# A change to a kernel

A Trainium2 kernel in Tile. Each change is traced through the code before it is run; then its result is given, and at the end why.

## The inputs

The reference program's inputs, by name, type and shape:

~~~text
x: float32 [8, 256, 320]
ctx_2048: float32 [8, 256, 512]
fside_S_0: float32 [256]
L0_xattn_Wq: float32 [320, 320]
L0_xattn_Wk: float32 [320, 512]
L0_xattn_Wv: float32 [320, 512]
L0_xattn_Wk_ip: float32 [320, 512]
L0_xattn_Wv_ip: float32 [320, 512]
L0_xattn_Wo: float32 [320, 320]
L0_xattn_bo: float32 [320]
L1_xattn_W_q: float32 [320, 320]
L1_xattn_W_k: float32 [512, 320]
L1_xattn_W_v: float32 [512, 320]
L1_xattn_W_k_ip: float32 [512, 320]
L1_xattn_W_v_ip: float32 [512, 320]
L1_xattn_W_out: float32 [320, 320]
L1_xattn_b_out: float32 [320]
~~~

## The kernel

This version passes the check below.

~~~python
from contextlib import ExitStack
import concourse.bass as bass
import concourse.tile as tile
from concourse import mybir
from concourse.masks import make_identity
from concourse._compat import with_exitstack
F32 = mybir.dt.float32
AF = mybir.ActivationFunctionType
ALU = mybir.AluOpType
AX = mybir.AxisListType
P = 128
B, S, C = 8, 256, 320
T, E = 256, 512
H, D = 20, 16
NE = E // P
CH = (0, 128, 192)
NC = len(CH)
QUADS = [(m, [8 * m + 2 * j + i for j in range(4)], i) for m in range(2) for i in range(2)]
QUADS += [(2, [16, 18, 17, 19], 2)]
NQ = len(QUADS)
NH = S // P
NPAIR = H // 2
HP = P // 2
QP = P // 4
TXT0 = 77
TXT1 = 252
NIP = T - TXT1
TC1 = TXT1 // 2
SCALE = 0.25
SEM_SCALE = 0.5
EPS2 = 1e-24
WV = D + NIP
W1 = WV + TC1
W2 = WV + TXT1
SHIFT = NQ + 1
@with_exitstack
def kernel_body(
    ctx: ExitStack,
    tc: tile.TileContext,
    x: bass.AP,
    xT: bass.AP,
    enc: bass.AP,
    encT: bass.AP,
    mask: bass.AP,
    WqT: bass.AP,
    WkT: bass.AP,
    WvT: bass.AP,
    WkipT: bass.AP,
    WvipT: bass.AP,
    WoT: bass.AP,
    bo: bass.AP,
    Wq1: bass.AP,
    Wk1: bass.AP,
    Wv1: bass.AP,
    Wkip1: bass.AP,
    Wvip1: bass.AP,
    Wo1: bass.AP,
    bo1: bass.AP,
    out: bass.AP,
):
    nc = tc.nc
    ET = mybir.EngineType
    ctx.enter_context(
        tc.manual_schedule(engines={ET.PE, ET.DVE, ET.Activation, ET.Pool})
    )
    const = ctx.enter_context(tc.tile_pool(name="const", bufs=1))
    io = ctx.enter_context(tc.tile_pool(name="io", bufs=2))
    bp = ctx.enter_context(tc.tile_pool(name="bp", bufs=2))
    work = ctx.enter_context(tc.tile_pool(name="work", bufs=3))
    small = ctx.enter_context(tc.tile_pool(name="small", bufs=2))
    PS = bass.MemoryType.PSUM
    ps_sc = ctx.enter_context(tc.tile_pool(name="ps_sc", bufs=1, space=PS))
    ps_mm = ctx.enter_context(tc.tile_pool(name="ps_mm", bufs=2, space=PS))
    ps_y = ctx.enter_context(tc.tile_pool(name="ps_y", bufs=2, space=PS))
    def mm_tile(name):
        return ps_mm.tile([P, 512], F32, tag="mm", name=name)
    def bc(ap, shape):
        return ap.to_broadcast(shape)
    def twice(*ts):
        for t in ts:
            nc.gpsimd.tensor_copy(t[:, :, C:], t[:, :, C - HP : C])
    def new_c(name, again=0):
        t = const.tile([P, NC, C + again], F32, tag=name, name=name)
        nc.gpsimd.memset(t[0:64, 2, :], 0.0)
        return t
    def new_e(name, pool=const, tag=None, again=0):
        return pool.tile([P, NE, C + again], F32, tag=tag or name, name=name)
    def load_c(t, w, eng):
        eng.dma_start(out=t[:, 0:2, 0:C], in_=w[0:256, :].rearrange("(m p) c -> p m c", p=P))
        eng.dma_start(out=t[64:128, 2, 0:C], in_=w[256:320, :])
    def load_e(t, w, eng):
        n = min(C, t.shape[2])
        eng.dma_start(out=t[:, :, 0:n], in_=w[:, 0:n].rearrange("(k p) c -> p k c", p=P))
    def load_tail(t, w, eng):
        eng.dma_start(
            out=t[:, :, C:], in_=w[:, C - HP :].rearrange("(k p) c -> p k c", p=P)
        )
    def load_xT(b, eng):
        t = io.tile([P, NC, S], F32, tag="xT", name=f"xT_{b}", bufs=1)
        eng.dma_start(out=t[:, 0:2, :], in_=xT[b, 0:256, :].rearrange("(m p) s -> p m s", p=P))
        eng.dma_start(out=t[:, 2, :], in_=xT[b, CH[2] :, :])
        bat[b]["xT"] = t
    def load_encT(b, eng):
        t = io.tile([P, NE, T], F32, tag="encT", name=f"encT_{b}")
        eng.dma_start(out=t, in_=encT[b].rearrange("(k p) t -> p k t", p=P))
        bat[b]["encT"] = t
    def load_resid(b):
        r = bat[b]
        r["x"] = io.tile([P, NH, C], F32, tag="x", name=f"x_{b}", bufs=1)
        nc.sync.dma_start(out=r["x"], in_=x[b].rearrange("(n p) c -> p n c", p=P))
        for half in range(NH):
            nc.gpsimd.tensor_tensor(r["x"][:, half, :], r["x"][:, half, :], bo_b, ALU.add)
    bat = [{} for _ in range(B)]
    load_xT(0, nc.sync)
    load_encT(0, nc.sync)
    wq, wq1 = new_c("wq", HP), new_c("wq1", HP)
    wo, wo1 = new_c("wo"), new_c("wo1")
    wk, wkip = new_e("wk", again=HP), new_e("wkip", again=HP)
    wk1 = const.tile([P, NE, C - HP], F32, tag="wk1", name="wk1")
    wv, wvip, wv1 = new_e("wv"), new_e("wvip"), new_e("wv1", again=NIP)
    wkip1, wvip1 = new_e("wkip1", bp, "gv0", HP), new_e("wvip1", bp, "gv1")
    bo_b = const.tile([P, C], F32, tag="bo_b", name="bo_b")
    bo1_b = const.tile([P, C], F32, tag="bo1_b", name="bo1_b")
    load_c(wq, WqT, nc.scalar)
    load_e(wk, WkT, nc.scalar)
    load_e(wkip, WkipT, nc.scalar)
    load_tail(wk, Wk1, nc.scalar)
    load_tail(wkip, Wk1, nc.scalar)
    load_e(wv, WvT, nc.scalar)
    load_e(wvip, WvipT, nc.scalar)
    ident = const.tile([P, P], F32, tag="ident", name="ident")
    make_identity(nc, ident)
    def band(t, parts, n, step):
        nc.gpsimd.memset(t, 1.0)
        nc.gpsimd.affine_select(
            out=t, in_=t, compare_op=ALU.is_ge, fill=0.0, base=0,
            pattern=[[-step, n]], channel_multiplier=1,
        )
        nc.gpsimd.affine_select(
            out=t, in_=t, compare_op=ALU.is_ge, fill=0.0, base=step - 1,
            pattern=[[step, n]], channel_multiplier=-1,
        )
    head_m = const.tile([P, 8], F32, tag="head_m", name="head_m")
    band(head_m, P, 8, D)
    quad_m = const.tile([P, 3], F32, tag="quad_m", name="quad_m")
    nc.vector.tensor_reduce(
        quad_m[:, 0:2], head_m.rearrange("p (j i) -> p i j", i=2), AX.X, ALU.add
    )
    nc.vector.tensor_tensor(quad_m[:, 2:3], head_m[:, 0:1], head_m[:, 2:3], ALU.add)
    for j in (5, 7):
        nc.vector.tensor_tensor(quad_m[:, 2:3], quad_m[:, 2:3], head_m[:, j : j + 1], ALU.add)
    tok_m = const.tile([P, 2], F32, tag="tok_m", name="tok_m")
    nc.gpsimd.memset(tok_m, 1.0)
    nc.gpsimd.affine_select(
        out=tok_m[:, 0:1], in_=tok_m[:, 0:1], compare_op=ALU.is_ge, fill=0.0,
        base=TXT0 - 1, pattern=[[0, 1]], channel_multiplier=-1,
    )
    nc.gpsimd.affine_select(
        out=tok_m[:, 1:2], in_=tok_m[:, 1:2], compare_op=ALU.is_ge, fill=0.0,
        base=-TXT0, pattern=[[0, 1]], channel_multiplier=1,
    )
    hn_m = const.tile([H * NIP, H], F32, tag="hn_m", name="hn_m")
    band(hn_m, H * NIP, H, NIP)
    def columns(w, k, m):
        return w[:, k, m * P : (m + 1) * P]
    twice(wq)
    NB = B * NIP
    ipnT = const.tile([P, NE, NB], F32, tag="ipnT", name="ipnT")
    kipA = const.tile([P, NC, NB], F32, tag="kipA", name="kipA")
    vipA = const.tile([NB, C], F32, tag="vipA", name="vipA")
    ip = {}
    def ip_squares(_):
        ip["n"] = work.tile([NB, E], F32, tag="et1", name="ip_n", bufs=2)
        ip["rn"] = small.tile([NB, 1], F32, tag="ip_rn", name="ip_rn", bufs=1)
        nc.vector.tensor_tensor_reduce(
            ip["n"], ip_sb, ip_sb, op0=ALU.mult, op1=ALU.add,
            scale=1.0, scalar=0.0, accum_out=ip["rn"],
        )
        nc.vector.tensor_scalar_max(ip["rn"], ip["rn"], EPS2)
    def ip_norm(_):
        nc.scalar.activation(ip["rn"], ip["rn"], AF.Sqrt)
        nc.vector.reciprocal(ip["rn"], ip["rn"])
        nc.vector.tensor_scalar_mul(ip["n"], ip_sb, ip["rn"])
    def ip_T(_):
        ip["T"] = work.tile([P, NE, NB], F32, tag="aT", name="ipT", bufs=2)
        ps = mm_tile("ps_ipT")
        for i, src in enumerate((ip_sb, ip["n"])):
            for k in range(NE):
                nc.tensor.transpose(
                    ps[:, (i * NE + k) * NB : (i * NE + k + 1) * NB],
                    src[:, k * P : (k + 1) * P],
                    ident[:NB, :NB],
                )
        for i, dst in enumerate((ip["T"], ipnT)):
            nc.vector.tensor_copy(
                dst.rearrange("p k n -> p (k n)"), ps[:, i * NE * NB : (i + 1) * NE * NB]
            )
    def ip_k(m):
        ps = mm_tile(f"ps_kip_{m}")
        for k in range(NE):
            nc.tensor.matmul(
                ps[:, :NB],
                columns(wkip1, k, m),
                ip["T"][:, k, :],
                start=(k == 0),
                stop=(k == NE - 1),
            )
        nc.vector.tensor_copy(kipA[:, m, :], ps[:, :NB])
    def ip_v(_):
        ps = mm_tile("ps_vip")
        project_rows(ps[:NB, :C], lambda k: ip["T"][:, k, :], wvip1)
        nc.vector.tensor_copy(vipA, ps[:NB, :C])
    def project_q(dst, src, w, ms, name):
        ps = mm_tile(f"{name}_{ms[0]}")
        for n, m in enumerate(ms):
            for i in range(NC):
                nc.tensor.matmul(
                    ps[:, n * S : (n + 1) * S],
                    columns(w, i, m),
                    src[:, i, :],
                    start=(i == 0),
                    stop=(i == NC - 1),
                )
        nc.scalar.mul(
            dst[:, ms[0] : ms[-1] + 1, :].rearrange("p m s -> p (m s)"),
            ps[:, : len(ms) * S],
            SCALE,
        )
    def project_k(parts, m, name):
        ps = mm_tile(f"{name}_{m}")
        for w, t0, t1, rhs in parts:
            for k in range(NE):
                nc.tensor.matmul(
                    ps[:, t0:t1],
                    columns(w, k, m),
                    rhs(k),
                    start=(k == 0),
                    stop=(k == NE - 1),
                )
        return ps
    def project_rows(ps, lhsT, w):
        for k in range(NE):
            nc.tensor.matmul(ps, lhsT(k), w[:, k, :], start=(k == 0), stop=(k == NE - 1))
    def transposed(src, dst, name):
        ps = mm_tile(f"{name}_ps")
        for m, c0 in enumerate(CH):
            nc.tensor.transpose(ps[:, m * P : (m + 1) * P], src[:, c0 : c0 + P], ident)
        nc.vector.tensor_copy(dst, ps[:, : NC * P].rearrange("p (m s) -> p m s", m=NC))
    def project_out(aT, w, resid, dst, name):
        ps = mm_tile(f"{name}_o")
        for m in range(NC):
            nc.tensor.matmul(
                ps[:, :C], aT[:, m, :], w[:, m, :], start=(m == 0), stop=(m == NC - 1)
            )
        nc.vector.tensor_tensor(dst, ps[:, :C], resid, ALU.add)
    def attn_T(attn, name):
        aT = work.tile([P, NC, P], F32, tag="aT", name=f"{name}_aT", bufs=2)
        transposed(attn, aT, f"{name}_aT")
        return aT
    def masked_q(qT, u, name):
        m, _, i = QUADS[u]
        qz = work.tile([P, S], F32, tag="qz", name=f"{name}_qz", bufs=2)
        nc.gpsimd.tensor_scalar_mul(qz, qT[:, m, :], quad_m[:, i : i + 1])
        return qz
    def scores(qz, kT, u, name):
        sc = [ps_sc.tile([P, NH, T], F32, tag=f"sc{j}", name=f"{name}_{j}") for j in range(4)]
        for half in range(NH):
            for j in range(4):
                rows = slice(j * QP, (j + 1) * QP)
                nc.tensor.matmul(
                    sc[j][:, half, :],
                    qz[rows, half * P : (half + 1) * P],
                    kT(j)[rows, :],
                    start=True,
                    stop=True,
                )
        return sc
    def unit(layer, b, g, sc, home):
        name = f"{layer}_{b}_{g}"
        nmx = (P, 2, NH, 2) if layer == 0 else (P, 2, NH)
        def pairs(pool, shape, tag, bufs):
            return [
                pool.tile(list(shape), F32, tag=tag, name=f"{tag}_{name}_{x}", bufs=bufs)
                for x in range(2)
            ]
        return {
            "b": b,
            "g": g,
            "sc": sc,
            "nmx": pairs(small, nmx, f"nmx{layer}", 4),
            "e": pairs(work, (P, 2, NH, T), f"e{home}", 2 + home),
            "et": pairs(work, (P, 2, 2, NH, P), f"et{home}", 2),
        }
    def transposed_probs(u, j, tn, t0, copy=None):
        x, i = divmod(j, 2)
        ps = u["sc"][j][:tn].rearrange("p n t -> p (n t)")
        v = ps.rearrange("p (c n s) -> p c n s", c=2, n=NH)
        for c in range(2):
            for half in range(NH):
                nc.tensor.transpose(
                    v[:, c, half, :],
                    u["e"][x][:, i, half, t0 + c * tn : t0 + (c + 1) * tn],
                    ident,
                )
        copy = copy or (nc.vector.tensor_copy if j < 3 else nc.scalar.copy)
        copy(u["et"][x][:tn, i].rearrange("p c n s -> p (c n s)"), ps)
    q0 = const.tile([P, NC, S], F32, tag="q0", name="q0")
    k0 = const.tile([P, NC, T], F32, tag="k0", name="k0")
    v0 = [const.tile([P, 2, H, 2, D], F32, tag=f"v0_{i}", name=f"v0_{i}") for i in range(2)]
    for t in v0:
        nc.gpsimd.memset(t[:, 1, :, 0, :], 0.0)
    q1 = const.tile([P, NC, S], F32, tag="q1", name="q1")
    W_K1 = T + TC1 + NIP
    k1 = const.tile([P, 2, W_K1], F32, tag="k1", name="k1")
    k1c = [const.tile([P, W_K1], F32, tag=f"k1c_{i}", name=f"k1c_{i}") for i in range(2)]
    def l0_q(b, ms):
        project_q(q0, bat[b]["xT"], wq, ms, f"q0_{b}")
    kt = const.tile([P, NC, TXT0], F32, tag="kt", name="kt")
    def load_texts(b):
        t = io.tile([P, NE, 2, TXT0], F32, tag="texts", name=f"texts_{b}", bufs=1)
        for i in range(2):
            nc.sync.dma_start(
                out=t[:, :, i, :],
                in_=encT[b + 1 - i].rearrange("(k p) t -> p k t", p=P)[:, :, :TXT0],
            )
        bat[b]["texts"] = t
    def l0_k(b, m):
        encT_b = bat[b]["encT"]
        two, kept = b >= 2 and b % 2 == 0, b >= 2 and b % 2 == 1
        ip = lambda k: encT_b[:, k, TXT0:T]
        if two:
            t0 = TXT0
            text = bat[b]["texts"]
            parts = [
                (wk, 0, 2 * TXT0, lambda k: text[:, k, :, :].rearrange("p i t -> p (i t)")),
                (wkip, 2 * TXT0, TXT0 + T, ip),
            ]
        elif kept:
            t0 = -TXT0
            parts = [(wkip, 0, T - TXT0, ip)]
        else:
            t0 = 0
            parts = [(wk, 0, TXT0, lambda k: encT_b[:, k, :TXT0]), (wkip, TXT0, T, ip)]
        ps = project_k(parts, m, f"k0_{b}")
        first = TXT0 if kept else 0
        low, high, kc = slice(0, HP), slice(HP, P), k1c[b % 2]
        if m < 2:
            nc.scalar.copy(k0[:, m, first:T], ps[:, t0 + first : t0 + T])
            if kept:
                nc.gpsimd.tensor_copy(k0[:, m, :TXT0], kt[:, m, :])
        else:
            for rows in (low, high):
                nc.scalar.copy(k0[rows, m, first:T], ps[low, t0 + first : t0 + T])
                if kept:
                    nc.scalar.copy(k0[rows, m, :TXT0], kt[low, m, :])
            for rows in (low, high):
                nc.scalar.copy(kc[rows, NIP + first : T], ps[high, t0 + first : t0 + TXT1])
                if kept:
                    nc.scalar.copy(kc[rows, NIP : NIP + TXT0], kt[high, m, :])
        if two:
            nc.scalar.copy(kt[:, m, :], ps[:, :TXT0])
    def l0_v(b, i):
        ps = mm_tile(f"v0_{b}_{i}")
        cols = slice(0, P) if i < 2 else slice(P, T)
        project_rows(ps[:, :C], lambda k: bat[b]["encT"][:, k, cols], wv if i == 0 else wvip)
        v = ps[:, :C].rearrange("p (h d) -> p h d", d=D)
        if i < 2:
            nc.scalar.mul(v0[b % 2][:, 0, :, i, :], v, tok_m[:, i : i + 1])
        else:
            nc.scalar.copy(v0[b % 2][:, 1, :, 1, :], v)
    SPAN0 = ((0, TXT0), (TXT0, T))
    def l0_begin(b, g):
        u = unit(0, b, g, scores(qz[0], lambda j: k0[:, QUADS[g][0], :], g, f"sc0_{b}_{g}"), 0)
        u["den"] = small.tile([P, NH, 4, 2], F32, tag="den0", name=f"den0_{b}_{g}")
        return u
    def l0_max(u, x):
        for j in range(2):
            for a, (t0, t1) in enumerate(SPAN0):
                nc.vector.tensor_reduce(
                    u["nmx"][x][:, j, :, a],
                    u["sc"][2 * x + j][:, :, t0:t1],
                    AX.X,
                    ALU.max,
                    negate=True,
                )
    def l0_exp(u, x):
        for j in range(2):
            for half in range(NH):
                for a, (t0, t1) in enumerate(SPAN0):
                    nc.scalar.activation(
                        u["e"][x][:, j, half, t0:t1],
                        u["sc"][2 * x + j][:, half, t0:t1],
                        AF.Exp,
                        bias=u["nmx"][x][:, j, half, a : a + 1],
                        accum_out=u["den"][:, half, 2 * x + j, a : a + 1],
                    )
    def l0_transposed(u, j):
        transposed_probs(u, j, P, 0)
    def l0_values(u):
        name = f"{u['b']}_{u['g']}"
        o = ps_y.tile([P, S], F32, tag="y", name=f"oT_{name}")
        heads = QUADS[u["g"]][1]
        for c in range(2):
            for j, h in enumerate(heads):
                nc.tensor.matmul(
                    o[j * QP : (j + 1) * QP, :],
                    v0[u["b"] % 2][:, c, h, :, :].rearrange("p a d -> p (a d)"),
                    u["et"][j // 2][:, j % 2, c, :, :].rearrange("p n s -> p (n s)"),
                    start=(c == 0),
                    stop=(c == 1),
                )
        u["rden"] = small.tile([P, NH, 4, 2], F32, tag="rden0", name=f"rden0_{name}")
        nc.vector.reciprocal(u["rden"], u["den"])
        u["o"] = work.tile([P, S], F32, tag="oT", name=f"oT_sb_{name}", bufs=1)
        nc.scalar.copy(u["o"], o)
    def l0_attn(u):
        r = bat[u["b"]]
        m, _, i = QUADS[u["g"]]
        name = f"{u['b']}_{u['g']}"
        if u["g"] == 0:
            r["attn"] = work.tile([P, NH, C], F32, tag="attn0", name=f"attn0_{name}", bufs=1)
        ps = ps_y.tile([P, S], F32, tag="y", name=f"o0_{name}")
        for half in range(NH):
            nc.tensor.transpose(
                ps[:, half * P : (half + 1) * P], u["o"][:, half * P : (half + 1) * P], ident
            )
        rden = u["rden"]
        o = work.tile([P, NH, 4, 2, D], F32, tag="o0", name=f"o0_sb_{name}", bufs=1)
        nc.vector.tensor_tensor(
            o.rearrange("p n j a d -> p (n j a) d"),
            ps.rearrange("p (x d) -> p x d", d=D),
            bc(rden.rearrange("p n j a -> p (n j a)").unsqueeze(2), [P, NH * 8, D]),
            ALU.mult,
        )
        for half in range(NH):
            at = r["attn"][:, half, m * P : min(m * P + P, C)].rearrange(
                "p (j i d) -> p i j d", i=2, d=D
            )
            nc.gpsimd.tensor_tensor(
                at[:, i] if m < 2 else at,
                o[:, half, :, 0, :] if m < 2 else o[:, half, :, 0, :].rearrange("p (i j) d -> p i j d", i=2),
                o[:, half, :, 1, :] if m < 2 else o[:, half, :, 1, :].rearrange("p (i j) d -> p i j d", i=2),
                ALU.add,
            )
    def l0_attn_T(b, half):
        r = bat[b]
        r["aT", half] = attn_T(r["attn"][:, half, :], f"p0_{b}_{half}")
    def l0_out(b, half):
        r = bat[b]
        if half == 0:
            r["x1"] = bp.tile([P, NH, C], F32, tag="x1", name=f"x1_{b}")
        project_out(
            r["aT", half], wo, r["x"][:, half, :], r["x1"][:, half, :], f"p0_{b}_{half}"
        )
    def l1_kip(b, m, k):
        for c0 in (0, T + TC1):
            nc.gpsimd.tensor_copy(k[:, c0 : c0 + NIP], kipA[:, m, b * NIP : (b + 1) * NIP])
    def l1_k(b, m):
        encT_b = bat[b]["encT"]
        ps = project_k([(wk1, 0, TXT1, lambda k: encT_b[:, k, :TXT1])], m, f"k1_{b}")
        nc.scalar.copy(k1[:, m, NIP:T], ps[:, :TXT1])
        nc.scalar.copy(k1[:, m, T : T + TC1], ps[:, :TC1])
        l1_kip(b, m, k1[:, m, :])
        if m == 0:
            kc = k1c[b % 2]
            nc.gpsimd.tensor_copy(kc[:, T : T + TC1], kc[:, NIP : NIP + TC1])
            l1_kip(b, 2, kc)
    def l1_ip(b):
        nc.gpsimd.tensor_copy(wv1[:, :, C:], ipnT[:, :, b * NIP : (b + 1) * NIP])
    def l1_gram(b, c):
        r = bat[b]
        encT_b = r["encT"]
        if c == 0:
            r["gv"] = [
                bp.tile([TC1, NPAIR, w + 2 * WV], F32, tag=f"gv{i}", name=f"gv{i}_{b}")
                for i, w in enumerate((3 * TC1, TC1))
            ]
        gv = r["gv"][c]
        ps = mm_tile(f"g{c}_{b}")
        n = TXT1 - c * TC1
        for k in range(NE):
            nc.tensor.matmul(
                ps[:TC1, :n],
                encT_b[:, k, c * TC1 : (c + 1) * TC1],
                encT_b[:, k, c * TC1 : TXT1],
                start=(k == 0),
                stop=(k == NE - 1),
            )
        blocks = ((TC1, 2.0), (0, 1.0), (TC1, 2.0)) if c == 0 else ((0, 1.0),)
        for i, (t0, f) in enumerate(blocks):
            nc.scalar.mul(
                gv[:, 0, WV + i * TC1 : WV + (i + 1) * TC1], ps[:TC1, t0 : t0 + TC1], f
            )
        n = len(blocks) * TC1
        nc.gpsimd.tensor_copy(
            gv[:, 1:, WV : WV + n],
            bc(gv[:, 0, WV : WV + n].unsqueeze(1), [TC1, NPAIR - 1, n]),
        )
    def l1_v(b, c):
        r = bat[b]
        encT_b, gv = r["encT"], r["gv"][c]
        ps = mm_tile(f"v1_{b}_{c}")
        project_rows(
            ps[:TC1, : C + NIP], lambda k: encT_b[:, k, c * TC1 : (c + 1) * TC1], wv1
        )
        v = ps[:TC1, :C].rearrange("p (g a d) -> p g a d", a=2, d=D)
        for a, c0 in enumerate((0, gv.shape[2] - WV)):
            nc.scalar.copy(gv[:, :, c0 : c0 + D], v[:, :, a, :])
            nc.scalar.copy(
                gv[:, :, c0 + D : c0 + WV],
                bc(ps[:TC1, C : C + NIP].unsqueeze(1), [TC1, NPAIR, NIP]),
            )
    def l1_image(b):
        r = bat[b]
        rows = work.tile([H * NIP, C], F32, tag="attn1", name=f"vip_rows_{b}", bufs=3)
        for n in range(NIP):
            nc.sync.dma_start(
                out=rows[n : H * NIP : NIP, :],
                in_=bc(vipA[b * NIP + n : b * NIP + n + 1, :].unsqueeze(1), [1, H, C]),
            )
        r["vip"] = bp.tile([H * NIP, H, D], F32, tag="vip", name=f"vip_{b}", bufs=1)
        nc.gpsimd.tensor_tensor(
            r["vip"],
            rows.rearrange("p (h d) -> p h d", d=D),
            bc(hn_m.unsqueeze(2), [H * NIP, H, D]),
            ALU.mult,
        )
    def l1_xT(b):
        r = bat[b]
        r["x1T"] = io.tile([P, NC, S], F32, tag="xT", name=f"x1T_{b}", bufs=1)
        for half in range(NH):
            cols = slice(half * P, (half + 1) * P)
            transposed(r["x1"][:, half, :], r["x1T"][:, :, cols], f"x1T_{b}_{half}")
        for half in range(NH):
            nc.gpsimd.tensor_tensor(r["x1"][:, half, :], r["x1"][:, half, :], bo1_b, ALU.add)
    def l1_q(b, ms):
        project_q(q1, bat[b]["x1T"], wq1, ms, f"q1_{b}")
    def is_odd(u):
        return [QUADS[u][1][2 * x] % 2 for x in range(2)]
    def l1_begin(b, g, home):
        r = bat[b]
        if g == 0:
            r["den1"] = small.tile([P, NH, H], F32, tag="den1", name=f"den1_{b}")
            r["n2"] = small.tile([P, NH, H], F32, tag="n2", name=f"n2_{b}")
            r["num1"] = bp.tile([P, NH, H, WV], F32, tag="num1", name=f"num1_{b}")
            r["aip"] = bp.tile([P, NH, H, NIP], F32, tag="aip", name=f"aip_{b}")
        odd = is_odd(g)
        m = QUADS[g][0]
        k = k1[:, m, :] if m < 2 else k1c[b % 2]
        keys = (k[:, W_K1 - T :], k[:, :T])
        u = unit(1, b, g, scores(qz[1], lambda j: keys[odd[j // 2]], g, f"sc1_{b}_{g}"), home)
        u["t0"] = [NIP * o for o in odd]
        return u
    def l1_image_scores(u, x, j, copy):
        h, sc = QUADS[u["g"]][1][2 * x + j], u["sc"][2 * x + j]
        ip = 0 if u["t0"][x] else TXT1
        copy(bat[u["b"]]["aip"][:, :, h, :], sc[:, :, ip : ip + NIP])
    def l1_max(u, x, image=True):
        t0 = u["t0"][x]
        for j in range(2):
            nc.vector.tensor_reduce(
                u["nmx"][x][:, j, :],
                u["sc"][2 * x + j][:, :, t0 : t0 + TXT1],
                AX.X,
                ALU.max,
                negate=True,
            )
            if image:
                l1_image_scores(u, x, j, nc.vector.tensor_copy)
    def l1_exp(u, x):
        t0 = u["t0"][x]
        for j in range(2):
            h = QUADS[u["g"]][1][2 * x + j]
            for half in range(NH):
                nc.scalar.activation(
                    u["e"][x][:, j, half, t0 : t0 + TXT1],
                    u["sc"][2 * x + j][:, half, t0 : t0 + TXT1],
                    AF.Exp,
                    bias=u["nmx"][x][:, j, half : half + 1],
                    accum_out=bat[u["b"]]["den1"][:, half, h : h + 1],
                )
    def l1_transposed(u, j, copy=None):
        transposed_probs(u, j, TC1, u["t0"][j // 2], copy)
    def l1_values(u, j, halves=range(NH), copy=nc.vector.tensor_copy):
        r = bat[u["b"]]
        h = QUADS[u["g"]][1][j]
        g, odd = divmod(h, 2)
        et, gv, t0 = u["et"][j // 2][:TC1, j % 2], r["gv"], u["t0"][j // 2]
        full, part, into = slice(0, W2), slice(0, W1), slice(0, W1)
        v0, g0 = 0, WV
        if odd:
            full, part, into = slice(W1, W1 + W2), slice(WV, WV + W1), slice(TC1, W2)
            v0, g0 = TXT1, 0
        for half in halves:
            y = ps_y.tile([P, W2], F32, tag="y", name=f"y_{u['b']}_{half}_{h}")
            nc.tensor.matmul(
                y, et[:, 1 - odd, half, :], gv[0][:, g, full], start=True, stop=False
            )
            nc.tensor.matmul(
                y[:, into], et[:, odd, half, :], gv[1][:, g, part], start=False, stop=True
            )
            e = u["e"][j // 2][:, j % 2, half, t0 : t0 + TXT1]
            nc.vector.tensor_tensor_reduce(
                e, y[:, g0 : g0 + TXT1], e, op0=ALU.mult, op1=ALU.add,
                scale=1.0, scalar=0.0, accum_out=r["n2"][:, half, h : h + 1],
            )
            copy(r["num1"][:, half, h, :], y[:, v0 : v0 + WV])
    ALL = slice(0, H)
    def by_head(r, name, b):
        if name not in r:
            r[name] = small.tile([P, NH, H], F32, tag=name, name=f"{name}_{b}", bufs=1)
        return r[name]
    def by_n(t):
        n = t.shape[2]
        return bc(t.unsqueeze(3), [P, NH, n, NIP])
    def l1_den(b, hs=ALL):
        r = bat[b]
        den = r["den1"][:, :, hs]
        nc.vector.reciprocal(by_head(r, "rden1", b)[:, :, hs], den)
        nc.vector.tensor_tensor(by_head(r, "nrm", b)[:, :, hs], den, den, ALU.mult)
    def l1_norm(b, hs=ALL):
        r = bat[b]
        n2 = r["n2"][:, :, hs]
        nrm = by_head(r, "nrm", b)[:, :, hs]
        nc.vector.scalar_tensor_tensor(nrm, nrm, EPS2, n2, ALU.mult, ALU.max)
        nc.scalar.activation(nrm, nrm, AF.Sqrt, scale=1.0 / SEM_SCALE**2)
        one = small.tile([P, 1], F32, tag="one", name=f"one_{b}", bufs=1)
        nc.scalar.activation(one, msk[:, 0:1], AF.Exp)
    def l1_fused(b, hs=ALL, eng=nc.gpsimd):
        r = bat[b]
        nrm = r["nrm"][:, :, hs]
        nc.vector.reciprocal(nrm, nrm)
        if "fus" not in r:
            r["fus"] = small.tile([P, NH, H, NIP], F32, tag="fus", name=f"fus_{b}", bufs=1)
        fus = r["fus"][:, :, hs, :]
        eng.tensor_tensor(fus, r["num1"][:, :, hs, D:], by_n(nrm), ALU.mult)
        eng.tensor_tensor(fus, fus, r["aip"][:, :, hs, :], ALU.add)
    def l1_fused_exp(b, hs=ALL, eng=nc.gpsimd):
        r = bat[b]
        fus, mx = r["fus"][:, :, hs, :], by_head(r, "mx", b)[:, :, hs]
        nc.vector.tensor_reduce(mx, fus, AX.X, ALU.max)
        eng.tensor_tensor(fus, fus, by_n(mx), ALU.subtract)
        f2 = fus.rearrange("p n h k -> p n (h k)")
        nc.scalar.activation(f2, f2, AF.Exp)
    def l1_probs(b, hs=ALL, eng=nc.gpsimd):
        r = bat[b]
        fus, g = r["fus"][:, :, hs, :], by_head(r, "gip", b)
        nc.vector.tensor_reduce(g[:, :, hs], fus, AX.X, ALU.add)
        nc.vector.reciprocal(g[:, :, hs], g[:, :, hs])
        for half in range(NH):
            eng.tensor_scalar_mul(g[:, half, hs], g[:, half, hs], msk[:, half : half + 1])
        eng.tensor_tensor(fus, fus, by_n(g[:, :, hs]), ALU.mult)
    def l1_text(b, hs=ALL):
        r = bat[b]
        if "attn1" not in r:
            r["attn1"] = [
                work.tile([P, C], F32, tag="attn1", name=f"attn1_{b}_{half}", bufs=3)
                for half in range(NH)
            ]
        for half in range(NH):
            nc.gpsimd.tensor_tensor(
                r["attn1"][half].rearrange("p (h d) -> p h d", d=D)[:, hs, :],
                r["num1"][:, half, hs, 0:D],
                bc(r["rden1"][:, half, hs].unsqueeze(2), [P, hs.stop - hs.start, D]),
                ALU.mult,
            )
    def l1_probs_T(b, hs=ALL, ps=None):
        r = bat[b]
        rows = hs.stop * NIP
        if ps is None:
            ps = mm_tile(f"pT_{b}")
        for half in range(NH):
            nc.tensor.transpose(
                ps[:rows, half * P : (half + 1) * P],
                r["fus"][:, half, : hs.stop, :].rearrange("p h k -> p (h k)"),
                ident,
            )
        if "pT" not in r:
            r["pT"] = small.tile([H * NIP, NH * P], F32, tag="pT", name=f"pT_sb_{b}", bufs=1)
        nc.vector.tensor_copy(r["pT"][:rows], ps[:rows, : NH * P])
    def l1_attn(b):
        r = bat[b]
        o = []
        for half in range(NH):
            o.append(mm_tile(f"ipo_{b}_{half}")[:, :C])
            nc.tensor.matmul(
                o[half],
                r["pT"][:, half * P : (half + 1) * P],
                r["vip"].rearrange("p h d -> p (h d)"),
                start=True,
                stop=True,
            )
        for half in range(NH):
            attn = r["attn1"][half]
            nc.vector.tensor_tensor(attn, attn, o[half], ALU.add)
    def l1_attn_T(b, half):
        r = bat[b]
        r["aT1", half] = attn_T(r["attn1"][half], f"p1_{b}_{half}")
    def l1_out(b, half):
        r = bat[b]
        osb = work.tile([P, C], F32, tag="attn1", name=f"osb_{b}_{half}", bufs=3)
        project_out(r["aT1", half], wo1, r["x1"][:, half, :], osb, f"p1_{b}_{half}")
        nc.sync.dma_start(out=out[b, half * P : (half + 1) * P, :], in_=osb)
    def l1_end(b, u):
        r = bat[b]
        first, last = slice(0, 16), slice(16, H)
        def tile(j, name):
            return ps_sc.tile([P, NH * S], F32, tag=f"sc{j}", name=f"end_{name}")
        def values(j, half):
            l1_values(u, j, (half,), nc.scalar.copy)
        def chunk(t, m):
            return t[:, CH[m] : CH[m] + P]
        def text(ps, ms):
            for i, m in enumerate(ms):
                for half in range(NH):
                    c0 = i * S + half * P
                    nc.tensor.matmul(
                        ps[:, c0 : c0 + P], chunk(r["attn1"][half], m), ident,
                        start=i == half == 0, stop=False,
                    )
        def image(ps, ms, hs):
            rows = hs.stop * NIP
            vip = r["vip"].rearrange("p h d -> p (h d)")[:rows]
            for i, m in enumerate(ms):
                nc.tensor.matmul(
                    ps[:, i * S : (i + 1) * S], chunk(vip, m), r["pT"][:rows],
                    start=False, stop=m == ms[-1],
                )
        def keep(ps, ms):
            n = len(ms)
            v = ps[:, : n * S].rearrange("p (m n s) -> p m n s", m=n, n=NH)
            for half, copy in enumerate((nc.vector.tensor_copy, nc.scalar.copy)):
                copy(aT[half][:, ms[0] : ms[0] + n, :], v[:, :, half, :])
        def project(half, m):
            nc.tensor.matmul(
                o[half][:, :C], aT[half][:, m, :], wo1[:, m, :], start=(m == 0), stop=(m == 2)
            )
        aT = [
            work.tile([P, NC, P], F32, tag="aT", name=f"end_aT_{half}", bufs=2)
            for half in range(NH)
        ]
        o = [tile(2 + half, f"o_{half}") for half in range(NH)]
        l1_den(b)
        l1_norm(b, first)
        values(0, 0)
        l1_text(b, first)
        values(0, 1)
        l1_fused(b, first)
        values(1, 0)
        values(1, 1)
        l1_fused_exp(b, first)
        sums = tile(0, "aT")
        text(sums, (0, 1))
        values(2, 0)
        values(2, 1)
        l1_probs(b, first)
        values(3, 0)
        values(3, 1)
        l1_norm(b, last)
        l1_text(b, last)
        l1_probs_T(b, first, tile(1, "pT"))
        l1_fused(b, last, nc.vector)
        l1_fused_exp(b, last, nc.vector)
        image(sums, (0, 1), first)
        keep(sums, (0, 1))
        sums = mm_tile("end_aT2")
        text(sums, (2,))
        l1_probs(b, last, nc.vector)
        project(0, 0)
        project(0, 1)
        project(1, 0)
        l1_probs_T(b, last, tile(1, "pT2"))
        project(1, 1)
        image(sums, (2,), last)
        keep(sums, (2,))
        for half, eng in enumerate((nc.sync, nc.scalar)):
            project(half, 2)
            osb = work.tile([P, C], F32, tag="attn1", name=f"osb_{b}_{half}", bufs=3)
            nc.vector.tensor_tensor(osb, o[half][:, :C], r["x1"][:, half, :], ALU.add)
            eng.dma_start(out=out[b, half * P : (half + 1) * P, :], in_=osb)
    msk = const.tile([P, NH], F32, tag="msk", name="msk")
    ip_sb = bp.tile([NB, E], F32, tag="num1", name="ip_sb")
    def load_late():
        load_e(wk1, Wk1, nc.gpsimd)
        load_e(wkip1, Wkip1, nc.gpsimd)
        load_e(wvip1, Wvip1, nc.gpsimd)
        for b in range(B):
            nc.gpsimd.dma_start(out=ip_sb[b * NIP : (b + 1) * NIP, :], in_=enc[b, TXT1:T, :])
        nc.gpsimd.dma_start(out=bo_b, in_=bo.partition_broadcast(P))
        load_e(wv1, Wv1, nc.gpsimd)
        load_c(wo, WoT, nc.gpsimd)
        load_c(wq1, Wq1, nc.gpsimd)
        load_c(wo1, Wo1, nc.gpsimd)
        nc.gpsimd.dma_start(out=bo1_b, in_=bo1.partition_broadcast(P))
        nc.gpsimd.dma_start(
            out=msk, in_=mask.rearrange("(n p) -> p n", p=P), allow_slow_non_contiguous=True
        )
    def fillers(n, place):
        b, s = divmod(n, NQ)
        ahead, now, last, old = b + 1, b, b - 1, b - 2
        plan = {
            (0, 0): [(l0_v, now, 2)],
            (0, 1): [(l0_q, now, (2,))],
            (0, 2): [(l0_attn_T, last, 0), (l1_image, old)],
            (0, 3): [(l0_attn_T, last, 1), (l0_out, last, 0), (l0_out, last, 1)],
            (0, 4): [(l1_k, last, 0)],
            (0, 5): [(l1_xT, last)],
            (0, 6): [(l1_q, last, (0, 1))],
            (1, 0): [(l0_k, now, 1)],
            (1, 1): [(l1_q, last, (2,))],
            (1, 4): [(l1_k, last, 1)],
            (1, 5): [(l1_ip, now), (l1_gram, now, 0)],
            (2, 0): [(l1_v, now, 0)],
            (2, 1): [(l1_gram, now, 1), (l1_den, old), (l1_norm, old)],
            (2, 2): [(l0_k, now, 2)],
            (2, 4): [(l0_v, ahead, 0), (l1_fused, old)],
            (2, 6): [(l1_fused_exp, old)],
            (3, 0): [(l1_v, now, 1)],
            (3, 3): [(l1_probs, old)],
            (3, 4): [(l0_q, ahead, (0, 1))],
            (3, 5): [(l1_probs_T, old), (l1_text, old), (l0_v, ahead, 1)],
            (4, 0): [(l0_k, ahead, 0)],
            (4, 1): [(l1_attn, old)],
            (4, 2): [(l1_attn_T, old, 0)],
            (4, 3): [(l1_attn_T, old, 1)],
            (4, 4): [(l1_out, old, 0)],
            (4, 5): [(l1_out, old, 1)],
        }
        if n <= NQ + 2:
            plan = (
                {
                    0: [(l0_v, 0, 0), (l0_v, 0, 1)],
                    1: [(l0_v, 0, 2)],
                },
                {
                    0: [(l0_k, 0, 1)],
                    1: [(l0_k, 0, 2)],
                    2: [(l0_q, 0, (2,))],
                },
                {
                    0: [(l1_gram, 0, 0), (l0_v, 1, 0)],
                    1: [(l0_k, 1, 0), (ip_squares, 0)],
                    2: [(ip_norm, 0)],
                },
                {
                    0: [(l0_v, 1, 1), (l0_q, 1, (0, 1))],
                    1: [(ip_T, 0), (l0_v, 1, 2)],
                    2: [(ip_v, 0)],
                },
                {
                    0: [(l1_ip, 0), (l1_v, 0, 0), (l1_v, 0, 1)],
                    1: [(ip_k, 0), (l1_gram, 0, 1)],
                    2: [(ip_k, 1)],
                },
                {
                    0: [(l0_k, 1, 1), (ip_k, 2), (l0_q, 1, (2,))],
                    1: [(l1_k, 0, 0)],
                    2: [(l0_attn_T, 0, 0), (l0_attn_T, 0, 1), (l0_out, 0, 0), (l0_out, 0, 1)],
                    5: [(l1_xT, 0)],
                    6: [(l1_q, 0, (0, 1))],
                },
                {
                    0: [(l1_k, 0, 1)],
                    1: [(l1_q, 0, (2,))],
                    2: [(l0_k, 1, 2)],
                    4: [(l1_ip, 1), (l1_gram, 1, 0)],
                    5: [(l1_gram, 1, 1)],
                },
                {
                    0: [(l1_v, 1, 0)],
                    4: [(l0_v, 2, 0)],
                },
            )[n]
            plan = {(s, at): f for at, f in plan.items()}
        for f, at, *args in plan.get((s, place), ()):
            if 0 <= at < B:
                f(at, *args)
    N0 = B * NQ
    def queries(layer, n):
        n -= SHIFT * layer
        if not 0 <= n < N0:
            return None
        b, g = divmod(n, NQ)
        return masked_q((q0, q1)[layer], g, f"sc{layer}_{b}_{g}")
    def part(f, u, *args):
        if u is not None:
            f(u, *args)
    def begin1(n):
        if qz[1] is None:
            return None
        return l1_begin(*divmod(n - SHIFT, NQ), 1 if n < N0 else n % 2)
    def both_layers(n, u, v1):
        u0 = l0_begin(*divmod(n, NQ))
        for pair in range(2):
            l0_max(u0, pair)
        l0_exp(u0, 0)
        late = n > NQ and n % NQ == 3
        if late:
            l0_exp(u0, 1)
        fillers(n, 0)
        if not late:
            l0_exp(u0, 1)
        part(l1_values, v1, 0, (0,))
        l0_transposed(u0, 0)
        part(l1_values, v1, 0, (1,))
        l0_transposed(u0, 1)
        part(l0_attn, u)
        fillers(n, 1)
        part(l1_values, v1, 1, (0,))
        l0_transposed(u0, 2)
        part(l1_values, v1, 1, (1,))
        l0_transposed(u0, 3)
        fillers(n, 2)
        part(l1_values, v1, 2)
        qz[1] = queries(1, n)
        qz[0] = queries(0, n + 1)
        fillers(n, 3)
        u1 = begin1(n)
        for pair in range(2):
            part(l1_max, u1, pair)
        part(l1_exp, u1, 0)
        fillers(n, 4)
        part(l1_exp, u1, 1)
        part(l1_values, v1, 3, (0,))
        part(l1_transposed, u1, 0)
        part(l1_transposed, u1, 1)
        fillers(n, 5)
        part(l1_values, v1, 3, (1,))
        part(l1_transposed, u1, 2)
        part(l1_transposed, u1, 3)
        fillers(n, 6)
        l0_values(u0)
        return u0, u1
    def layer_1(n, u, v1):
        fillers(n, 0)
        fillers(n, 1)
        part(l0_attn, u)
        u1 = begin1(n)
        if (n + 1 - SHIFT) % NQ:
            qz[1] = queries(1, n + 1)
        for pair in range(2):
            l1_max(u1, pair, False)
            l1_values(v1, pair, (0,), nc.scalar.copy)
            l1_exp(u1, pair)
            l1_values(v1, pair, (1,))
            fillers(n, 2 + pair)
        for head in range(4):
            l1_image_scores(u1, head // 2, head % 2, nc.scalar.copy)
        fillers(n, 4)
        part(l1_values, v1, 2)
        for head in range(4):
            if head == 2:
                fillers(n, 5)
            part(l1_transposed, u1, head, nc.scalar.copy)
        part(l1_values, v1, 3)
        fillers(n, 6)
        return None, u1
    l0_q(0, (0, 1))
    l0_k(0, 0)
    qz = [queries(0, 0), None]
    before = (None, None)
    for n in range(N0 + SHIFT):
        b, s = divmod(n, NQ)
        if s == 1 and 0 < b < B:
            load_resid(b)
        if s == (2 if b else 1) and b + 1 < B:
            load_encT(b + 1, nc.sync if b else nc.scalar)
        if s == 3 and b % 2 and b + 1 < B:
            load_texts(b + 1)
        if s == (3 if b else 2) and b + 1 < B:
            load_xT(b + 1, nc.sync if b else nc.scalar)
        before = (both_layers if n < N0 else layer_1)(n, *before)
        if n + 1 == N0 or n >= N0 and (n + 1 - SHIFT) % NQ == 0:
            qz[1] = queries(1, n + 1)
        if n == 0:
            load_late()
            twice(wkip1, wq1)
            load_resid(0)
    l1_end(B - 1, before[1])
_OUTS = [((B, S, C), "float32")]
def kernel(**inputs):
    import numpy as _np
    import concourse.bacc as _bacc
    import concourse.tile as _tile
    from concourse import mybir as _mybir
    from concourse.bass_utils import run_bass_kernel_spmd as _run
    def get(name):
        return _np.asarray(inputs[name])
    x, enc = get("x"), get("ctx_2048")
    given = {
        "x": x,
        "xT": x.transpose(0, 2, 1),
        "enc": enc,
        "encT": enc.transpose(0, 2, 1),
        "mask": get("fside_S_0"),
        "WqT": get("L0_xattn_Wq").T,
        "WkT": get("L0_xattn_Wk").T,
        "WvT": get("L0_xattn_Wv").T,
        "WkipT": get("L0_xattn_Wk_ip").T,
        "WvipT": get("L0_xattn_Wv_ip").T,
        "WoT": get("L0_xattn_Wo").T,
        "bo": get("L0_xattn_bo"),
        "Wq1": get("L1_xattn_W_q"),
        "Wk1": get("L1_xattn_W_k"),
        "Wv1": get("L1_xattn_W_v"),
        "Wkip1": get("L1_xattn_W_k_ip"),
        "Wvip1": get("L1_xattn_W_v_ip"),
        "Wo1": get("L1_xattn_W_out"),
        "bo1": get("L1_xattn_b_out"),
    }
    nc = _bacc.Bacc("TRN2", target_bir_lowering=False, num_devices=1)
    arrays, args = {}, []
    for name, a in given.items():
        a = _np.ascontiguousarray(a)
        arrays[f"in_{name}_dram"] = a
        args.append(
            nc.dram_tensor(
                f"in_{name}_dram", a.shape, _mybir.dt.from_np(a.dtype), kind="ExternalInput"
            ).ap()
        )
    for i, (shape, dtype) in enumerate(_OUTS):
        dt = _mybir.dt.from_np(_np.dtype(dtype))
        args.append(nc.dram_tensor(f"out_{i}_dram", shape, dt, kind="ExternalOutput").ap())
    with _tile.TileContext(nc) as tc:
        kernel_body(tc, *args)
    r = _run(nc, [arrays], core_ids=[0])
    got = tuple(r.results[0][f"out_{i}_dram"] for i in range(len(_OUTS)))
    return got[0]
~~~

## The check

Each version is built for the chip and then run in the instruction-level simulator with its race detector on. The run must end, and the outputs must be finite and agree with the reference within bounds. A version can fail by a data race, a semaphore race, a deadlock, NaN or inf, wrong values, a read of memory that it has not written, or a refusal by the build. The simulator fills memory that was never written with NaN and refuses most reads of bytes that still belong to an earlier tile. Tile gives a tile its slot at its first write; tiles of one tag take their slots in the order in which the code first writes them, while other ready work may be reordered; a deadlock over slots is found when the kernel is built.

## Change 1, to the kernel above

~~~diff
--- before.py
+++ after.py
@@ -872,6 +872,23 @@
                 },
             )[n]
             plan = {(s, at): f for at, f in plan.items()}
+        if b % 2 == 0 and b >= 2 and ahead < B:
+            plan[3, 4] = [(l0_q, ahead, (0,))]
+            plan[4, 0] = [(l0_q, ahead, (1,)), (l0_k, ahead, 0)]
+        if (b, s) == (1, 4):
+            plan[4, 4] = [(l0_v, ahead, 2)]
+        if (b, s) == (2, 0):
+            plan[0, 0], plan[0, 1] = plan[0, 1], []
+        if b == B - 1:
+            plan[2, 1] = [(l1_den, old), (l1_norm, old)]
+            plan[2, 2] = []
+            plan[2, 4] = [(l1_gram, now, 1), (l1_fused, old)]
+            plan[3, 0] = [(l0_k, now, 2)]
+            plan[3, 4] = [(l1_k, now, 0)]
+            plan[4, 0] = [(l1_v, now, 1)]
+        if b == B:
+            plan[0, 4] = [(l1_k, last, 1)]
+            plan[1, 4] = []
         for f, at, *args in plan.get((s, place), ()):
             if 0 <= at < B:
                 f(at, *args)
@@ -894,7 +911,7 @@
         for pair in range(2):
             l0_max(u0, pair)
         l0_exp(u0, 0)
-        late = n > NQ and n % NQ == 3
+        late = n > NQ and n % NQ == (3 if n < N0 - NQ else 4)
         if late:
             l0_exp(u0, 1)
         fillers(n, 0)
~~~

### Trace

1. The diff, in order.
 - For b = 2, 4, 6: `l0_q(ahead, (0, 1))` at (3,4) splits into m=0 at (3,4) and m=1 at (4,0), before `l0_k(ahead, 0)`. Touches q0, xT, tag mm.
 - At (1,4): `l0_v(2, 2)` is placed at (4,4). Touches v0[0], encT_2.
 - At (2,0): `l0_q(2, (2,))` moves to (0,0), and place (0,1) is empty.
 - For b = 7: gram block 1 moves to (2,4), `l0_k(7,2)` to (3,0), `l1_k(7,0)` to (3,4), `l1_v(7,1)` to (4,0). Touches gv1, k0, k1c[1], k1, wv1.
 - For b = 8: (0,4) holds `l1_k(7,1)`, and (1,4) is empty.
 - `late` is s == 4 instead of 3 once n >= 35. Only the order of `l0_exp(u0, 1)` against `fillers(n, 0)` changes.

2. Is any call dropped by the overwritten dictionary entries? The short plan covers n <= 7, that is up to (1,2), and none of the new conditions holds there.
 - b even: (3,4) held only the q call. (4,0) held only `l0_k(ahead, 0)`, which is repeated.
 - (1,4): place (4,4) held `l1_out` for old = -1, which the `0 <= at < B` test drops anyway.
 - b = 7: (2,1) keeps den and norm. (2,4) keeps `l1_fused`; its lost `l0_v` had at = 8. (3,0) lost `l1_v(7,1)`, which returns at (4,0). The old (3,4) and (4,0) calls had at = 8.
 - b = 8: (0,4) was `l1_k(7,0)`, now done at n=38, and (1,4) was `l1_k(7,1)`, now at n=40.
 No call is lost and none is doubled, provided `l0_v(2,2)` is taken out of (2,0). The tuple assignment evaluates the right side first: (0,0) becomes the q call and the old `l0_v(now, 2)` goes away.

3. q0 on the split trips, with b=2 as the first. QUADS put g 0,1 on m=0, g 2,3 on m=1, g 4 on m=2. Reads of q0 are in `masked_q`, made for n+1. For g=3 of batch 2 (m=1) that happens at n=12. At n=13 the query is g=4, m=2, made before place 4. The m=0 write at n=13 place 4 therefore overwrites nothing live. The m=1 write at n=14 place 0 follows the last m=1 read at n=12. The first new reads are m=0 at n=14, after place 2, and m=1 at n=16. Batches 4 and 6 repeat this with n shifted by 10 and 20.

4. Shapes of the split: `dst[:, 1:2, :]` gives 256 columns and `ps[:, : len(ms) * S]` is 256. This is the form that ms = (2,) uses. Each call writes `ps[:, 0:256]` of one mm bank with start on i == 0, so no second group opens there.

5. The xT slot, bufs=1, shared with x1T. Does the later read at (4,0) collide with another tile? `load_xT(b+1)` is issued before s=3. The next tile of the tag is x1T, first written at (0,5) of the following batch. The remaining reader, `l0_q(now, (2,))`, is at (0,1), or at (0,0) when b=2. Both come ahead of it, so the slot chain keeps its order.

6. `l0_q(2, (2,))` at n=10 place 0. The last read of the old q0[:,2] is the g=4 query of batch 1, at n=8. The next is at n=13. xT_2 was loaded at n=8. No live value is lost.

7. `l0_v(2, 2)` at n=9 place 4 writes `v0[0][:, 1, :, 1, :]`. Can batch 1 read it? `l0_values` takes `v0[u["b"] % 2]`, so batch 1 reads v0[1], also at the end of n=9. Batch 0's last read was n=4. encT_2 was loaded at n=7 into encT_0's slot, whose last reader was `l1_k(0,1)` at n=6. The first need is n=10's `l0_values`, later in order.

8. `l0_k(7, 2)` at n=38 place 0. The branch is kept (b odd): it reads kt[:,2], written by `l0_k(6,2)` at n=32. A batch 8 does not exist to overwrite it. It writes k0[:,2]: last old read g=4 at n=34, first new read `l0_begin` at n=39. It writes k1c[1]: the layer-1 read of batch 5, g=4, is at 29 + 6 = 35; the read of batch 7, g=4, is at 39 + 6 = 45. Both sides hold.

9. `l1_k(7, 0)` at n=38 place 4 overwrites k1[:,0] while layer 1 is still in batch 6. Which chunk is live? Batch 6 layer 1 runs n = 36..40 with m = 0,0,1,1,2. `begin1(38)` uses m=1 and comes ahead of place 4. Chunk 0 was last read at n=37. With m == 0 the call also copies `kc[:, NIP : NIP + TC1]` of k1c[1], which step 8 filled at place 0 of the same n: columns from NIP + 77 from ps, and NIP to NIP + 77 from kt. The order l0_k then l1_k(·,0) is kept, four places apart. The copy crosses from ScalarE to GpSimd through a tracked tile, and only PE, DVE, Activation and Pool keep code order; Tile adds the waits for the dependency.

10. `l1_k(7, 1)` at n=40 place 4 writes k1[:,1], last read by g=3 of batch 6 at n=39, next by g=2 of batch 7 at n=43. `begin1(41)` reads k1[:,0], complete since n=38. `layer_1` does call `fillers(n, 4)`. encT_7 has no successor, so its reads may run this late.

11. gv1_7. The tile objects are made at c == 0, (1,5). The gv1 slot is taken at its first write, now n=37 place 4. With bufs=2 it displaces gv1_5, whose last reads are `l1_values` of batch 5, g=4, at n=36. There is no circle: the old readers precede the new writer on every engine's order. The gram's start at c=1 has its own mm tile. In `l1_v(7,1)` at n=39, `r["gv"]` exists and wv1's tail was set by `l1_ip(7)` at n=36, with no later `l1_ip`. First use of gv of batch 7: `l1_values` at n=42.

12. The `late` change. At n=38 `l0_exp(u0, 1)` follows `l0_k(7,2)`. Can ScalarE block? Its k0 copies wait on PE's projection, issued before the transposes that need pair 1's exps; the projection needs encT_7, wkip and an mm slot, none awaiting those exps. At n=39 the exps go before `l1_v(7,1)`'s copies, and they need only scores and nmx. In both cases each instruction waits only on instructions earlier in the code. The sc banks are unchanged: transposes into sc[2] and sc[3] still follow both exps.

13. The mm tag, bufs=2: each moved call allocates one tile and evacuates it inside the call, so no tile is held across moved calls. Sizes do not grow.

14. Weighing: no moved call crosses a reader of the old value or falls behind its first consumer. The riskiest new access is `l1_k(7, 0)` writing k1[:,0] and reading k1c[1] at n=38. It closes on `m = QUADS[g][0]` being 1 for g=2 and on `plan[3, 0] = [(l0_k, now, 2)]` standing before it. The forecast is that the version passes.

Verdict before the run: it passes the check (chance of passing: 95 in 100).

### Result

The version passed the check. It also gave the right result on a Trainium2 chip.

## Why change 1 passed

A near version deadlocked:

~~~text
DeadlockException: Deadlock detected!
Tile x1T_6_7742 (needed by I-7747, InstTensorCopy from kernel.py::248) is waiting for a slot of tag 'xT' of pool 'io' (bufs=1); all of that tag's slots are held by xT_7_7097.
If the tiles on a line above must be live at the same time, raise bufs= for their tag or give some of them another tag.
  line 1041, in kernel: with _tile.TileContext(nc) as tc:
~~~

From that version to this one:

~~~diff
--- before.py
+++ after.py
@@ -881,7 +881,7 @@
             plan[0, 0], plan[0, 1] = plan[0, 1], []
         if b == B - 1:
-            plan[0, 1] = []
+            plan[2, 1] = [(l1_den, old), (l1_norm, old)]
             plan[2, 2] = []
-            plan[2, 4] = [(l0_q, now, (2,)), (l1_fused, old)]
+            plan[2, 4] = [(l1_gram, now, 1), (l1_fused, old)]
             plan[3, 0] = [(l0_k, now, 2)]
             plan[3, 4] = [(l1_k, now, 0)]
~~~

The place where this could most easily break is the single slot of tag "xT". `load_xT` and `l1_xT` share it with bufs=1, so `x1T_6` can take the slot only after the last read of `xT_7`.

In this version `(0, 1): [(l0_q, now, (2,))]` stays in force for b = 7. That call reads `xT_7` at n=35 place 1. `l1_xT(6)` first writes `x1T_6` at n=35 place 5, so the reader precedes the new owner.

The near version emptied `plan[0, 1]` and put `(l0_q, now, (2,))` in `plan[2, 4]`, which is n=37 place 4. The write of `x1T_6` then needs a slot that `xT_7` keeps until matmuls two trips later. PE runs in code order, and `l1_q(6, (0, 1))`, at n=35 place 6, stands before those matmuls and needs `x1T_6`. The circle closes. The message names both tiles; I-7747 is likely the copy in `transposed`.

The deciding rule comes from the code and the message: with bufs=1 and manually ordered engines, no reader of the old tile may stand on its engine behind an instruction that needs the next tile of the tag.

The q0, k0, k1, k1c and gv1 moves also keep each old reader before its new writer.

The trace in hindsight. The forecast was right. Step 5 decided it: it names the shared slot, places `x1T` at (0,5) and the last q reader at (0,1), or (0,0) when b=2. Steps 8 to 12 close the b = 7 and b = 8 moves, and their trips recount correctly: k1 chunk 0 is last read at n=37 and rewritten at n=38; chunk 1 is last read at n=39 and rewritten at n=40. Step 14 names `l1_k(7, 0)` as the riskiest access, while the near run points to the xT slot already closed in step 5. The pass settles the slot circles asked about in steps 11 and 12, and the chip run gave right values too.

To carry over. When a projection call is moved between filler places and its source's tag has bufs=1, find the next tile of that tag and check that, on the in-order engines, the last read of the old tile still comes before that tile's first write.
